# A change to a kernel

A Trainium2 kernel in raw Bass. Each change is traced through the code before it is run; then its result is given, and at the end why.

## The inputs

From the reference program:

~~~python
kernel_name = 'mk_adj_resnorm_d1_adj_r2_c26ffe'
_drawn_inputs = setup_inputs
def setup_inputs(seed: int=0):
    np.random.seed(seed)
    _w = jnp.asarray
    def _rec_inputs():
        import jax
        import jax.numpy as jnp
        _gk = jax.random.key(seed)
        x = 7.22e-05 + 1 * jax.random.normal(jax.random.fold_in(_gk, 1), (128, 64, 512), jnp.float32)
        _a = jax.random.bernoulli(jax.random.fold_in(_gk, 2), 0.125, (128, 64, 64))
        _a = jnp.logical_or(_a, jnp.eye(64, dtype=bool))
        adj = _a.astype(jnp.int32)
        return (x, adj)
    x, adj = _rec_inputs()
    def _L0_gnn_setup():
        import jax, jax.numpy as jnp
        import numpy as np
        import math
        D_MODEL = 512
        N_HEADS = 16
        D_HEAD = D_MODEL // N_HEADS
        B, S = (4, 1024)
        key = jax.random.key(seed)
        ks = jax.random.split(key, 10)
        x = jax.random.normal(ks[0], (B, S, D_MODEL), dtype=jnp.float32)
        mask = jax.random.randint(ks[1], (B, S, S), 0, 2, dtype=jnp.int32)
        eye = jnp.eye(S, dtype=jnp.int32)[None]
        mask = jnp.maximum(mask, eye)
        std = 1.0 / math.sqrt(D_MODEL)
        Wq = jax.random.normal(ks[2], (D_MODEL, D_MODEL), dtype=jnp.float32) * std
        Wk = jax.random.normal(ks[3], (D_MODEL, D_MODEL), dtype=jnp.float32) * std
        Wv = jax.random.normal(ks[4], (D_MODEL, D_MODEL), dtype=jnp.float32) * std
        Wo = jax.random.normal(ks[5], (D_MODEL, D_MODEL), dtype=jnp.float32) * std
        bq = jnp.zeros((D_MODEL,), dtype=jnp.float32)
        bk = jnp.zeros((D_MODEL,), dtype=jnp.float32)
        bv = jnp.zeros((D_MODEL,), dtype=jnp.float32)
        bo = jnp.zeros((D_MODEL,), dtype=jnp.float32)
        return {'x': x, 'mask': mask, 'Wq': Wq, 'bq': bq, 'Wk': Wk, 'bk': bk, 'Wv': Wv, 'bv': bv, 'Wo': Wo, 'bo': bo}
    _L0_gnn_all = _L0_gnn_setup()
    _L0_gnn_in = {k: v for k, v in _L0_gnn_all.items() if k in ('Wq', 'bq', 'Wk', 'bk', 'Wv', 'bv', 'Wo', 'bo')}
    del _L0_gnn_all
    return {'x': x, 'adj': adj, 'L0_gnn_Wq': _L0_gnn_in['Wq'], 'L0_gnn_bq': _L0_gnn_in['bq'], 'L0_gnn_Wk': _L0_gnn_in['Wk'], 'L0_gnn_bk': _L0_gnn_in['bk'], 'L0_gnn_Wv': _L0_gnn_in['Wv'], 'L0_gnn_bv': _L0_gnn_in['bv'], 'L0_gnn_Wo': _L0_gnn_in['Wo'], 'L0_gnn_bo': _L0_gnn_in['bo']}
def setup_inputs(seed=0):
    import zlib
    import numpy as np
    out = dict(_drawn_inputs(seed))
    spreads = {'L0_gnn_bq': (0.0, 0.1),
     'L0_gnn_bk': (0.0, 0.1),
     'L0_gnn_bv': (0.0, 0.1),
     'L0_gnn_bo': (0.0, 0.1)}
    factors = {}
    for name, (base, spread) in spreads.items():
        noise = np.random.default_rng([zlib.crc32(name.encode()), seed]).standard_normal(out[name].shape)
        drawn = base * np.exp(spread * noise) if base else spread * noise
        out[name] = jnp.asarray(drawn.astype(out[name].dtype))
    for name, factor in factors.items():
        out[name] = (out[name] * factor).astype(out[name].dtype)
    return out
~~~

## The kernel

This version passes the check below. Parts that the changes do not touch are left out, as marked.

~~~python
from contextlib import ExitStack
import concourse.bass as bass
from concourse import mybir
F32 = mybir.dt.float32
F32R = mybir.dt.float32r
I32 = mybir.dt.int32
ALU = mybir.AluOpType
ACT = mybir.ActivationFunctionType
AX_X = mybir.AxisListType.X
P = 128
GRAPHS, NODES, D = 128, 64, 512
HEADS = 16
DH = D // HEADS
KC = D // P
HC = P // DH
SQ = 32
TILES = GRAPHS * NODES // P
GT = 4
GROUPS = TILES // GT
SCALE = float(DH) ** -0.5
EPS = 1e-5
MASKED = -3.0e38
DMA = 16
LOOP = 2 * GT
# ... lines 25 to 31 stand in the diff
def attention_kernel(nc, xt_dram, x_dram, adj_dram, w_dram, b_dram, out_dram):
    ctx = ExitStack()
    with ctx:
        def sb(name, shape, dt=F32):
            return ctx.enter_context(nc.sbuf_tensor(name, shape, dt))
        def sem(name):
            return ctx.enter_context(nc.semaphore(name))
        w_hi = [sb(f"w{n}_hi", [P, KC, D], F32R) for n in "qkvo"]
        w_lo = [sb(f"w{n}_lo", [P, KC, D], F32R) for n in "qkvo"]
        x_raw = sb("x_raw", [P, 2, KC, D])
        x_hi = sb("x_hi", [P, 2, KC, D], F32R)
        x_lo = sb("x_lo", [P, 2, KC, D], F32R)
        qt = sb("qt", [P, 2, KC, D])
        kt = sb("kt", [P, 2, KC, D])
        kt_diag = sb("kt_diag", [P, KC, 2, HC, NODES])
# ... lines 47 to 56 stand in the diff
        bv = sb("bv", [P, D])
        bo = sb("bo", [P, D])
        top = sb("top", [P, 2, HEADS])
        total = sb("total", [P, 2, HEADS])
        inverse = sb("inverse", [P, 2, HEADS])
        stats = sb("stats", [P, 2, 6])
        moments = sb("moments", [P, 2, 2])
        shifted = sb("shifted", [P, 2, 1])
        rstd = sb("rstd", [P, 2, 1])
# ... lines 66 to 84 stand in the diff
        w_lo_done = sem("w_lo_done")
        const_done, warm_done = sem("const_done"), sem("warm_done")
        x_hi_done = sem("x_hi_done")
        x_lo_done = sem("x_lo_done")
        q_proj, k_proj = sem("q_proj"), sem("k_proj")
        q_done, k_done = sem("q_done"), sem("k_done")
        bias_done = sem("bias_done")
        v_proj, v_done = sem("v_proj"), sem("v_done")
        first_spread = sem("first_spread")
        spread_done = sem("spread_done")
        zeroed = sem("zeroed")
        scored = sem("scored")
        masked = sem("masked")
        topped = sem("topped")
# ... lines 99 to 103 left out
        squares_done = sem("squares_done")
        pt_done = sem("pt_done")
        mixed = sem("mixed")
        ot_hi_done = sem("ot_hi_done")
        ot_lo_done = sem("ot_lo_done")
        y_proj = sem("y_proj")
        row_biased = sem("row_biased")
        row_added = sem("row_added")
        row_stats = sem("row_stats")
        row_moments = sem("row_moments")
        row_shifted = sem("row_shifted")
        row_rstd = sem("row_rstd")
        row_done = sem("row_done")
        pe_went_on, dve_went_on, pool_went_on = sem("pe_went_on"), sem("dve_went_on"), sem("pool_went_on")
        w_raw = [qt[:, 1], kt[:, 1], row[:, :, :], soft[:, :, :].rearrange("p a (c n) -> p (a c) n", n=D)]
        def by_head(ap):
            return ap.rearrange("p (h k) -> p h k", k=NODES)
        def run_slots(eng, slot, peeled):
            for c in range(GT):
                slot(0, c)
# ... lines 124 to 130 stand in the diff
            ops.tensor_tensor(by_head(soft[:, c % 2, :]), by_head(soft[:, c % 2, :]),
                              inverse[:, c % 2, :].unsqueeze(2).to_broadcast([P, HEADS, NODES]),
                              ALU.mult).then_inc(normed, 1)
        def spread(copy, c, r, chunks):
            f, t = slice(r * DH, (r + 1) * DH), c % GT
            return copy(kt_diag[f, chunks, :, r, :],
                        kt[f, c // GT % 2, chunks, t * P:(t + 1) * P].rearrange("p c (g k) -> p c g k", g=2))
        block = ctx.enter_context(nc.Block())
        @block.sync
        def _(sp):
            def load_x(i, c):
# ... lines 142 to 149 stand in the diff
                sp.dma_start(row[:, c % 4], x_dram[8 * i + c]).then_inc(row_in[c % 4], DMA)
            for kc in range(KC):
                sp.dma_start(w_raw[0][:, kc, :], w_dram[0][:, kc, :]).then_inc(wq_in[kc], DMA)
                sp.dma_start(x_raw[:, 0, kc, :], xt_dram[0, :, kc, :]).then_inc(x0_in[kc], DMA)
            for kc in range(KC):
                sp.dma_start(w_raw[1][:, kc, :], w_dram[1][:, kc, :]).then_inc(wk_in[kc], DMA)
            for dst, src in zip((bq, bk, bv, bo), b_dram):
                sp.dma_start(dst[:, :], src).then_inc(b_in, DMA)
            sp.dma_start(w_raw[2], w_dram[2]).then_inc(w_in[2], DMA)
            load_adj(0, 0)
            load_x(0, GT)
            sp.dma_start(w_raw[3], w_dram[3]).then_inc(w_in[3], DMA)
            sp.wait_ge(x_hi_done, KC)
            sp.wait_ge(x_lo_done, KC)
# ... lines 164 to 184 stand in the diff
        @block.tensor
        def _(pe):
            def split_matmul(out, kc, left_hi, left_lo, right_hi, right_lo):
                nc.tensor.matmul(out, left_hi, right_hi, start=kc == 0, stop=False)
                nc.tensor.matmul(out, left_hi, right_lo, start=False, stop=False)
                return nc.tensor.matmul(out, left_lo, right_hi, start=False, stop=kc == KC - 1)
            def project_v(i, c, kc):
# ... lines 192 to 201 stand in the diff
                    last.then_inc(v_proj, 1)
            def project_q_chunk(i, c, kc, bank):
                buf, m = c // GT % 2, slice(c % GT * P, (c % GT + 1) * P)
# ... lines 205 to 214 stand in the diff
                if c != 3:
                    wait_for(pe, k_done, J)
                if c % GT == 0 and c > 0:
                    pe.wait_ge(x_hi_done, J + GT)
                    pe.wait_ge(x_lo_done, J + GT)
                for kc in range(KC):
                    if c == 0:
                        pe.wait_ge(w_hi_done, KC + kc + 1)
                        pe.wait_ge(w_lo_done, KC + kc + 1)
# ... lines 224 to 238 stand in the diff
            def score(i, c, kc):
                T, buf, t = 8 * i + c, c // GT % 2, c % GT
                if t == 0 and c < LAST:
                    pe.wait_ge(q_done, T + kc + 1)
                elif t % 2 == 0 and c >= LAST:
                    pe.wait_ge(q_done, LAST + t + kc // 2 + 1)
                if c == 0:
                    pe.wait_ge(first_spread, kc + 1)
                elif kc == 0:
                    pe.wait_ge(spread_done, T)
                if kc == 0:
                    wait_for(pe, masked, T - 1)
                for graph in range(2):
                    rows = slice(t * P + graph * NODES, t * P + (graph + 1) * NODES)
                    last = nc.tensor.matmul(
                        psum_s[graph * NODES:(graph + 1) * NODES, c % 2, kc // 2,
                               kc % 2 * HC * NODES:(kc % 2 + 1) * HC * NODES],
                        qt[:, buf, kc, rows], kt_diag[:, kc, graph, :, :].rearrange("p h k -> p (h k)"),
                        start=True, stop=True)
                if kc == KC - 1:
                    last.then_inc(scored, 1)
            def mix(i, c):
# ... lines 261 to 290 stand in the diff
                for kc in range(KC):
                    nc.tensor.matmul(y_bank(c), ot_hi[:, kc, :], w_hi[3][:, kc, :], start=kc == 0, stop=False)
                    nc.tensor.matmul(y_bank(c), ot_hi[:, kc, :], w_lo[3][:, kc, :], start=False, stop=False)
                pe.wait_ge(ot_lo_done, T + 1)
                for kc in range(KC):
                    last = nc.tensor.matmul(y_bank(c), ot_lo[:, kc, :], w_hi[3][:, kc, :],
                                            start=False, stop=kc == KC - 1)
                last.then_inc(y_proj, 1)
            def slot(i, c):
                if c < TILES:
                    score(i, c, 0)
                    score(i, c, 1)
                    score(i, c, 2)
# ... lines 304 to 338 stand in the diff
                pe.wait_ge(w_hi_done, kc + 1)
# ... lines 340 to 347 stand in the diff
                if project == "q":
                    project_q(0, c)
# ... lines 350 to 356 stand in the diff
            def split_x(i, c):
                buf, t = c // GT % 2, c % GT
                if t == 0:
                    act.wait_ge(x_in[buf], DMA * (i + c // GT // 2 + (1 if buf else 0)))
                    if c >= 2 * GT:
                        act.wait_ge(q_proj, 8 * i + c - GT)
                if c >= 2 * GT:
# ... lines 364 to 370 stand in the diff
                    act.wait_ge(scored, J - m - GT)
                nc.scalar.activation(qt[:, buf, m, :], bank, ACT.Identity,
                                     bias=bq[:, m:m + 1], scale=1.0).then_inc(q_done, 1)
            def read_k(i, c, bank=psum_k[:, :]):
                J, buf, m = 8 * i + c, c // GT % 2, c % GT
                act.wait_ge(k_proj, J + 1)
                if c >= 2 * GT:
# ... lines 378 to 391 stand in the diff
                T = 8 * i + c
                act.wait_ge(centred, T + 1)
                nc.scalar.activation(soft[:, c % 2, :], soft[:, c % 2, :], ACT.Exp,
                                     scale=SCALE).then_inc(exped, 1)
            def spread_k(i, c):
                T = 8 * i + c
                act.wait_ge(scored, T)
                if c >= LAST:
                    if c % 2 == 0:
                        act.wait_ge(k_done, LAST + c % GT + 2)
                elif c % GT == 0:
                    act.wait_ge(k_done, T + GT)
                for r in range(HC):
                    last = spread(nc.scalar.copy, c, r, slice(0, KC))
                last.then_inc(spread_done, 1)
            def read_ot(i, c):
# ... lines 408 to 435 stand in the diff
                elif n == 1:
                    act.wait_ge(wk_in[kc], DMA)
                elif kc == 0:
                    act.wait_ge(w_in[n], DMA)
                nc.scalar.copy(w_hi[n][:, kc, :], w_raw[n][:, kc, :]).then_inc(w_hi_done, 1)
            for kc in range(KC):
                split_w(0, kc)
                act.wait_ge(x0_in[kc], DMA)
                nc.scalar.copy(x_hi[:, 0, kc, :], x_raw[:, 0, kc, :]).then_inc(x_hi_done, 1)
            for kc in range(KC):
# ... lines 446 to 459 stand in the diff
                    elif n < 4:
                        split_x(0, GT + part)
                    else:
                        split_w(3, part)
            run_slots(act, slot, 3)
        @block.vector
        def _(dve):
            def split_x(i, c):
                buf, rows = c // GT % 2, slice(c % GT * P, (c % GT + 1) * P)
                dve.wait_ge(x_hi_done, 8 * i + c + 1)
                nc.vector.tensor_tensor(x_lo[:, buf, :, rows], x_raw[:, buf, :, rows],
                                        x_hi[:, buf, :, rows].bitcast(F32), ALU.subtract).then_inc(x_lo_done, 1)
            def read_v(i, c):
                T = 8 * i + c
                dve.wait_ge(v_proj, T + 1)
                wait_for(dve, mixed, T - 1)
                nc.vector.tensor_tensor(v[:, c % 2, :], psum_v[:, :], bv[:, :], ALU.add).then_inc(v_done, 1)
            def mask(i, c):
                T = 8 * i + c
                if c % GT == 0:
                    dve.wait_ge(bias_done, 2 * i + c // GT + 1)
                dve.wait_ge(scored, T + 1)
                wait_for(dve, pt_done, T - 1)
                nc.vector.tensor_tensor(
                    by_head(soft[:, c % 2, :]),
                    psum_s[:, c % 2].rearrange("p b (h k) -> p (b h) k", k=NODES),
                    bias[:, c // GT % 2, c % GT, :].unsqueeze(1).to_broadcast([P, HEADS, NODES]),
                    ALU.add).then_inc(masked, 1)
                dve.wait_ge(masked, T + 1)
                nc.vector.tensor_reduce(top[:, c % 2, :], by_head(soft[:, c % 2, :]), AX_X,
                                        ALU.max).then_inc(topped, 1)
            def transpose(i, c):
# ... lines 492 to 506 stand in the diff
                T = 8 * i + c
                dve.wait_ge(exped, T + 1)
                nc.vector.tensor_reduce(total[:, c % 2, :], by_head(soft[:, c % 2, :]), AX_X,
                                        ALU.add).then_inc(summed, 1)
                dve.wait_ge(summed, T + 1)
                nc.vector.reciprocal(inverse[:, c % 2, :], total[:, c % 2, :]).then_inc(inverted, 1)
            def split_ot(i, c):
# ... lines 514 to 524 stand in the diff
                dve.wait_ge(row_biased, T + 1)
                nc.vector.tensor_tensor(row[:, c % 4, :], y_bank(c), row[:, c % 4, :],
                                        ALU.add).then_inc(row_added, 1)
                dve.wait_ge(row_added, T + 1)
                nc.vector.bn_stats(stats[:, c % 2, :], row[:, c % 4, :]).then_inc(row_stats, 1)
                dve.wait_ge(row_stats, T + 1)
                dve.sem_inc(dve_went_on, 1)
                nc.vector.bn_aggr(moments[:, c % 2, :], stats[:, c % 2, :]).then_inc(row_moments, 1)
            def norm_row(i, c):
                T = 8 * i + c
                dve.wait_ge(row_rstd, T + 1)
# ... lines 536 to 568 stand in the diff
                                        w_hi[n][:, kc, :].bitcast(F32), ALU.subtract).then_inc(w_lo_done, 1)
            nc.vector.memset(w_hi[3][:, 0, :].bitcast(F32), 0.0).then_inc(warm_done, 1)
            for kc in range(KC):
                split_w(0, kc)
                dve.wait_ge(x_hi_done, kc + 1)
                nc.vector.tensor_tensor(x_lo[:, 0, kc, :], x_raw[:, 0, kc, :],
                                        x_hi[:, 0, kc, :].bitcast(F32), ALU.subtract).then_inc(x_lo_done, 1)
            def spread_first(kc):
                dve.wait_ge(k_done, kc + 1)
                for r in range(HC):
                    last = spread(nc.vector.tensor_copy, 0, r, slice(kc, kc + 1))
                last.then_inc(first_spread, 1)
            for kc in range(KC):
                split_w(1, kc)
            dve.wait_ge(zeroed, 1)
            spread_first(0)
            for kc in range(KC):
                split_w(2, kc)
            spread_first(1)
            dve.wait_ge(b_in, DMA * 4)
            for c in range(GT, 2 * GT):
                split_x(0, c)
            for half in range(2):
                spread_first(2 + half)
                split_w(3, 2 * half)
                split_w(3, 2 * half + 1)
            dve.wait_ge(w_lo_done, 4 * KC)
# ... lines 596 to 608 stand in the diff
                pool.wait_ge(row_in[c % 4], DMA * (2 * i + c // 4 + 1))
                nc.gpsimd.tensor_tensor(row[:, c % 4, :], row[:, c % 4, :], bo[:, :],
                                        ALU.add).then_inc(row_biased, 1)
            def centre(i, c):
                pool.wait_ge(topped, 8 * i + c + 1)
                nc.gpsimd.tensor_tensor(by_head(soft[:, c % 2, :]), by_head(soft[:, c % 2, :]),
                                        top[:, c % 2, :].unsqueeze(2).to_broadcast([P, HEADS, NODES]),
                                        ALU.subtract).then_inc(centred, 1)
            def make_rstd(i, c):
                T = 8 * i + c
                pool.wait_ge(row_moments, T + 1)
                nc.gpsimd.tensor_tensor(shifted[:, c % 2, :], moments[:, c % 2, 1:2], eps[:, :],
                                        ALU.add).then_inc(row_shifted, 1)
                pool.wait_ge(row_shifted, T + 1)
                nc.gpsimd.tensor_tensor(rstd[:, c % 2, :], shifted[:, c % 2, :], minus_half[:, :],
                                        ALU.pow).then_inc(row_rstd, 1)
# ... lines 625 to 638 stand in the diff
            pool.wait_ge(const_done, 1)
            make_bias(0, 0)
            pool.wait_ge(b_in, DMA * 4)
            run_slots(pool, slot, 1)
_SHAPES = {"xt": (GROUPS, P, KC, D), "x": (TILES, P, D), "adj": (GROUPS, P, GT, NODES)}
def kernel(x, adj, L0_gnn_Wq, L0_gnn_bq, L0_gnn_Wk, L0_gnn_bk, L0_gnn_Wv, L0_gnn_bv, L0_gnn_Wo, L0_gnn_bo):
    import numpy as np
    import concourse.bacc as bacc
    from concourse.bass_utils import run_bass_kernel_spmd
    x, adj = np.asarray(x), np.asarray(adj)
    rows = x.reshape(TILES, P, D)
    arrays = {
        "xt": np.ascontiguousarray(x.reshape(GROUPS, GT * P, KC, P).transpose(0, 3, 2, 1)),
        "x": np.ascontiguousarray(rows),
        "adj": np.ascontiguousarray(adj.reshape(GROUPS, GT, P, NODES).transpose(0, 2, 1, 3)),
    }
    for name, w in zip("qkvo", (L0_gnn_Wq, L0_gnn_Wk, L0_gnn_Wv, L0_gnn_Wo)):
        arrays["w" + name] = np.ascontiguousarray(np.asarray(w).reshape(KC, P, D).transpose(1, 0, 2))
    for name, b in zip("qkvo", (L0_gnn_bq, L0_gnn_bk, L0_gnn_bv, L0_gnn_bo)):
        b = np.asarray(b)
        arrays["b" + name] = np.ascontiguousarray(b.reshape(KC, P).T if name in "qk" else b.reshape(1, D))
# ... lines 660 to 663 left out
    out = nc.dram_tensor("out_rows", (TILES, P, D), F32, kind="ExternalOutput").ap()
    by_feature = [dram[f"in_b{n}"] for n in "qk"]
    on_all_rows = [dram[f"in_b{n}"].to_broadcast([P, D]) for n in "vo"]
# ... lines 667 to 669 left out
    return result.results[0]["out_rows"].reshape(GRAPHS, NODES, D)
~~~

## The check

Each version is built for the chip and then run in the instruction-level simulator with its race detector on. The run must end, and the outputs must be finite and agree with the reference within bounds. A version can fail by a data race, a semaphore race, a deadlock, NaN or inf, wrong values, a read of memory that it has not written, or a refusal by the build. The simulator fills memory that was never written with NaN and refuses most reads of bytes that still belong to an earlier tile.

## Change 1, to the kernel above

~~~diff
--- before.py
+++ after.py
@@ -25,7 +25,7 @@
 START = [("k", 0), ("q", 2), ("k", 1), ("q", 3), ("k", 2), ("k", 3)]
 LAST = TILES - GT
 UNITS = {LAST - 4: (0, 1), LAST - 3: (2,), LAST - 2: (3,), LAST - 1: (4, 5), LAST: (6,), LAST + 1: (7,)}
-WARM_START, WARM_PT, WARM_OT, WARM_LAST_PT = 9, 20, 7, 6
+WARM_START, WARM_LAST_PT = 9, 8
 def wait_for(eng, sem, count):
     if not isinstance(count, int) or count > 0:
         eng.wait_ge(sem, count)
@@ -47,10 +47,10 @@
         v = sb("v", [P, 2, D])
         row = sb("row", [P, 4, D])
         soft = sb("soft", [P, 2, HEADS * NODES])
-        pt = sb("pt", [P, HEADS, NODES])
+        pt = sb("pt", [P, HEADS, P])
         ot_hi = sb("ot_hi", [P, KC, P], F32R)
         ot_lo = sb("ot_lo", [P, KC, P], F32R)
-        adj = sb("adj", [P, 2, GT, NODES], I32)
+        adj = sb("adj", [P, GT, NODES], I32)
         bias = sb("bias", [P, 2, GT, NODES])
         bq = sb("bq", [P, KC])
         bk = sb("bk", [P, KC])
@@ -66,19 +66,19 @@
         eps = sb("eps", [P, 1])
         minus_half = sb("minus_half", [P, 1])
         psum_s = ctx.enter_context(nc.psum_tensor("psum_s", [P, 2, 2, D], F32))
-        psum_o = ctx.enter_context(nc.psum_tensor("psum_o", [P, 2, D], F32))
+        psum_ot = ctx.enter_context(nc.psum_tensor("psum_ot", [P, D], F32))
+        psum_y = ctx.enter_context(nc.psum_tensor("psum_y", [P, D], F32))
         psum_v = ctx.enter_context(nc.psum_tensor("psum_v", [P, D], F32))
         psum_k = ctx.enter_context(nc.psum_tensor("psum_k", [P, D], F32))
-        psum_y, psum_q = psum_o[:, 0], psum_o[:, 1]
         def y_bank(c):
-            return {TILES - 2: psum_v[:, :], TILES - 1: psum_k[:, :]}.get(c, psum_y)
+            return {TILES - 2: psum_k, TILES - 1: psum_v}.get(c, psum_y)[:, :]
         wq_in = [sem(f"wq_in{n}") for n in range(KC)]
         wk_in = [sem(f"wk_in{n}") for n in range(KC)]
         x0_in = [sem(f"x0_in{n}") for n in range(KC)]
         w_in = {2: sem("wv_in"), 3: sem("wo_in")}
         b_in = sem("b_in")
         x_in = [sem("x_in0"), sem("x_in1")]
-        adj_in = [sem("adj_in0"), sem("adj_in1")]
+        adj_in = sem("adj_in")
         row_in = [sem(f"row_in{n}") for n in range(4)]
         stored = [sem(f"stored{n}") for n in range(4)]
         w_hi_done = sem("w_hi_done")
@@ -124,7 +124,7 @@
             with eng.Fori(0, (GROUPS - 1 - peeled) // 2) as i:
                 for c in range(GT, GT + LOOP):
                     slot(i, c)
-            for c in range(TILES - peeled * GT, TILES + 2):
+            for c in range(TILES - peeled * GT, TILES + 3):
                 slot(0, c)
         def norm(eng, ops, i, c):
             eng.wait_ge(inverted, 8 * i + c + 1)
@@ -142,8 +142,7 @@
                 g, buf = 2 * i + c // GT, c // GT % 2
                 sp.dma_start(x_raw[:, buf], xt_dram[g]).then_inc(x_in[buf], DMA)
             def load_adj(i, c):
-                g, buf = 2 * i + c // GT, c // GT % 2
-                sp.dma_start(adj[:, buf], adj_dram[g]).then_inc(adj_in[buf], DMA)
+                sp.dma_start(adj[:, :, :], adj_dram[2 * i + c // GT]).then_inc(adj_in, DMA)
             def load_row(i, c):
                 if c >= 4:
                     sp.wait_ge(stored[c % 4], DMA * (2 * i + c // 4))
@@ -164,21 +163,20 @@
             load_x(0, 2 * GT)
             sp.wait_ge(w_hi_done, 3 * KC)
             sp.wait_ge(w_lo_done, 3 * KC)
-            load_row(0, 0)
             def slot(i, c):
                 T = 8 * i + c
                 if c % GT == 0 and c < TILES - GT:
-                    wait_for(sp, bias_done, 2 * i + c // GT)
+                    sp.wait_ge(bias_done, 2 * i + c // GT + 1)
                     load_adj(i, c + GT)
                 if c % GT == 0 and c < TILES - 3 * GT:
                     sp.wait_ge(x_hi_done, T + 2 * GT)
                     sp.wait_ge(x_lo_done, T + 2 * GT)
                     load_x(i, c + 3 * GT)
-                if c < TILES - 1:
-                    load_row(i, c + 1)
-                if c >= 2:
-                    sp.wait_ge(row_done, T - 1)
-                    sp.dma_start(out_dram[T - 2], row[:, (c - 2) % 4]).then_inc(stored[(c - 2) % 4], DMA)
+                if c < TILES:
+                    load_row(i, c)
+                if c >= 3:
+                    sp.wait_ge(row_done, T - 2)
+                    sp.dma_start(out_dram[T - 3], row[:, (c - 3) % 4]).then_inc(stored[(c - 3) % 4], DMA)
             run_slots(sp, slot, 3)
             for n in range(4):
                 sp.wait_ge(stored[n], DMA * TILES // 4)
@@ -192,10 +190,14 @@
                 T, buf, at = 8 * i + c, c // GT % 2, slice(c % GT * P, (c % GT + 1) * P)
                 if kc == 0:
                     if c == 0:
-                        pe.wait_ge(k_done, KC)
                         pe.wait_ge(w_hi_done, 3 * KC)
                         pe.wait_ge(w_lo_done, 3 * KC)
-                    wait_for(pe, v_done, T)
+                    if c <= LAST - GT:
+                        pe.wait_ge(q_done, T + GT)
+                    elif len(UNITS.get(c - 1, ())) > 1:
+                        pe.wait_ge(q_done, LAST + UNITS[c - 1][1] // 2 + 1)
+                    else:
+                        pe.wait_ge(v_done, T)
                 last = split_matmul(psum_v[:, :], kc, x_hi[:, buf, kc, at], x_lo[:, buf, kc, at],
                                     w_hi[2][:, kc, :], w_lo[2][:, kc, :])
                 if kc == KC - 1:
@@ -205,10 +207,12 @@
                 return split_matmul(bank, kc, w_hi[0][:, kc, m], w_lo[0][:, kc, m],
                                     x_hi[:, buf, kc, :], x_lo[:, buf, kc, :])
             def project_q(i, c):
-                if c < 2 * GT:
+                if c < GT:
                     pe.wait_ge(q_done, c)
+                else:
+                    pe.wait_ge(v_done, 8 * i + c - GT + 1)
                 for kc in range(KC):
-                    last = project_q_chunk(i, c, kc, psum_q)
+                    last = project_q_chunk(i, c, kc, psum_v[:, :])
                 last.then_inc(q_proj, 1)
             def project_k(i, c, bank=psum_k[:, :]):
                 J, buf, m = 8 * i + c, c // GT % 2, slice(c % GT * P, (c % GT + 1) * P)
@@ -224,15 +228,14 @@
                     last = split_matmul(bank, kc, w_hi[1][:, kc, m], w_lo[1][:, kc, m],
                                         x_hi[:, buf, kc, :], x_lo[:, buf, kc, :])
                 last.then_inc(k_proj, 1)
-            def project_unit(n):
+            def project_unit(n, bank):
                 buf, half, w, proj = LAST // GT % 2, n // 4 * 2 * P, 1 - n % 2, (k_proj, q_proj)[n % 2]
                 if n == 0:
                     pe.wait_ge(x_hi_done, TILES)
                     pe.wait_ge(x_lo_done, TILES)
-                pe.wait_ge((q_done, k_done)[n % 2], LAST + (n + 1) // 2)
                 for m in (n // 2 % 2 * 2, n // 2 % 2 * 2 + 1):
                     for kc in range(KC):
-                        last = split_matmul(psum_k[:, m % 2 * 2 * P:(m % 2 + 1) * 2 * P], kc,
+                        last = split_matmul(bank[:, m % 2 * 2 * P:(m % 2 + 1) * 2 * P], kc,
                                             w_hi[w][:, kc, m * P:(m + 1) * P], w_lo[w][:, kc, m * P:(m + 1) * P],
                                             x_hi[:, buf, kc, half:half + 2 * P], x_lo[:, buf, kc, half:half + 2 * P])
                 last.then_inc(proj, 1)
@@ -261,30 +264,22 @@
                 T = 8 * i + c
                 pe.wait_ge(pt_done, T + 1)
                 pe.wait_ge(v_done, T + 1)
-                if c < TILES - 1:
-                    wait_for(pe, row_added, T)
-                if c == 0:
-                    pe.wait_ge(q_done, GT + 2)
-                elif c < LAST - GT:
-                    pe.wait_ge(q_done, T + GT + 1)
                 pe.sem_inc(pe_went_on, 1)
-                for kc in range(KC):
-                    for r in range(HC):
-                        h = kc * HC + r
-                        for graph in range(2):
-                            keys = slice(graph * NODES, (graph + 1) * NODES)
-                            last = nc.tensor.matmul(
-                                psum_o[r * DH:(r + 1) * DH, graph, kc * NODES:(kc + 1) * NODES],
-                                v[keys, c % 2, h * DH:(h + 1) * DH], pt[keys, h, :],
-                                start=True, stop=True)
+                for h in range(HEADS):
+                    r, kc = h % HC, h // HC
+                    last = nc.tensor.matmul(psum_ot[r * DH:(r + 1) * DH, kc * P:(kc + 1) * P],
+                                            v[:, c % 2, h * DH:(h + 1) * DH], pt[:, h, :],
+                                            start=True, stop=True)
                 last.then_inc(mixed, 1)
             def project_out(i, c):
                 T = 8 * i + c
                 pe.wait_ge(ot_hi_done, T + 1)
-                if c < TILES - 2:
-                    pe.wait_ge(ot_lo_done, T + 1)
-                elif c == TILES - 2:
+                if c == TILES - 2:
+                    pe.wait_ge(q_done, TILES)
+                elif c == TILES - 1:
                     pe.wait_ge(v_done, TILES)
+                else:
+                    wait_for(pe, row_added, T)
                 if c == 0:
                     pe.wait_ge(w_hi_done, 4 * KC)
                     pe.wait_ge(w_lo_done, 4 * KC)
@@ -304,35 +299,27 @@
                     project_v(i, c, 0)
                     project_v(i, c, 1)
                     score(i, c, 3)
-                if c == 1:
-                    project_q(0, 1 + GT)
-                elif 2 <= c <= TILES and c != TILES - 1:
-                    if c == TILES:
-                        keep_warm(WARM_LAST_PT)
-                    mix(i, c - 1)
-                if c < TILES:
                     project_v(i, c, 2)
                     project_v(i, c, 3)
-                if c == 1:
-                    mix(0, 0)
-                elif c == TILES - 1:
-                    pe.wait_ge(q_done, TILES)
-                    keep_warm(WARM_PT)
-                    mix(0, c - 1)
-                    keep_warm(WARM_OT)
+                if 2 <= c <= TILES + 1:
+                    project_out(i, c - 2)
                 if c < LAST - GT:
                     project_k(i, c + GT)
-                elif len(UNITS.get(c, ())) > 1:
-                    project_unit(UNITS[c][0])
-                if 1 <= c <= TILES:
-                    project_out(i, c - 1)
-                if c < LAST - GT and c != 1:
                     project_q(i, c + GT)
                 elif c in UNITS:
-                    project_unit(UNITS[c][-1])
+                    n = UNITS[c][0]
+                    pe.wait_ge((q_done, k_done)[n % 2], LAST + (n + 1) // 2)
+                    project_unit(n, psum_k)
+                    if len(UNITS[c]) > 1:
+                        pe.wait_ge(v_done, c + 1)
+                        project_unit(UNITS[c][1], psum_v)
+                if c == TILES:
+                    keep_warm(WARM_LAST_PT)
+                if 1 <= c <= TILES:
+                    mix(i, c - 1)
             def keep_warm(count):
                 for _ in range(count):
-                    nc.tensor.matmul(psum_k[:, :], w_hi[3][:, 0, 0:P], w_hi[3][:, 0, :], start=True, stop=True)
+                    nc.tensor.matmul(psum_v[:, :], w_hi[3][:, 0, 0:P], w_hi[3][:, 0, :], start=True, stop=True)
             pe.wait_ge(warm_done, 1)
             keep_warm(WARM_START)
             for kc in range(KC):
@@ -340,8 +327,8 @@
                 pe.wait_ge(w_lo_done, kc + 1)
                 pe.wait_ge(x_hi_done, kc + 1)
                 pe.wait_ge(x_lo_done, kc + 1)
-                first = project_q_chunk(0, 0, kc, psum_q)
-                second = project_q_chunk(0, 1, kc, psum_y)
+                first = project_q_chunk(0, 0, kc, psum_v[:, :])
+                second = project_q_chunk(0, 1, kc, psum_ot[:, :])
             first.then_inc(q_proj, 1)
             second.then_inc(q_proj, 1)
             for project, c in START:
@@ -350,7 +337,7 @@
                 elif c < 3:
                     project_k(0, c)
                 else:
-                    project_k(0, c, psum_v[:, :])
+                    project_k(0, c, psum_ot[:, :])
             run_slots(pe, slot, 3)
         @block.scalar
         def _(act):
@@ -364,7 +351,7 @@
                     act.wait_ge(v_proj, 8 * i + c - 2 * GT + 1)
                 rows = slice(t * P, (t + 1) * P)
                 nc.scalar.copy(x_hi[:, buf, :, rows], x_raw[:, buf, :, rows]).then_inc(x_hi_done, 1)
-            def read_q(i, c, bank=psum_q):
+            def read_q(i, c, bank=psum_v[:, :]):
                 J, buf, m = 8 * i + c, c // GT % 2, c % GT
                 act.wait_ge(q_proj, J + 1)
                 if c >= 2 * GT:
@@ -378,14 +365,14 @@
                     act.wait_ge(scored, J - m - GT)
                 nc.scalar.activation(kt[:, buf, m, :], bank, ACT.Identity,
                                      bias=bk[:, m:m + 1], scale=1.0).then_inc(k_done, 1)
-            def read_unit(n):
+            def read_unit(n, bank):
                 buf, half = LAST // GT % 2, n // 4 * 2 * P
                 to, b, proj, done = ((kt, bk, k_proj, k_done), (qt, bq, q_proj, q_done))[n % 2]
                 act.wait_ge(proj, LAST + n // 2 + 1)
                 act.wait_ge(scored, LAST - GT)
                 for m in (n // 2 % 2 * 2, n // 2 % 2 * 2 + 1):
                     last = nc.scalar.activation(
-                        to[:, buf, m, half:half + 2 * P], psum_k[:, m % 2 * 2 * P:(m % 2 + 1) * 2 * P],
+                        to[:, buf, m, half:half + 2 * P], bank[:, m % 2 * 2 * P:(m % 2 + 1) * 2 * P],
                         ACT.Identity, bias=b[:, m:m + 1], scale=1.0)
                 last.then_inc(done, 1)
             def exp(i, c):
@@ -408,28 +395,24 @@
                 T = 8 * i + c
                 act.wait_ge(mixed, T + 1)
                 wait_for(act, y_proj, T)
-                nc.scalar.copy(ot_hi[:, :, :].rearrange("p c (b q) -> p b c q", b=2),
-                               psum_o[:, :, 0:KC * NODES].rearrange("p b (c q) -> p b c q", q=NODES)
-                               ).then_inc(ot_hi_done, 1)
+                nc.scalar.copy(ot_hi[:, :, :].rearrange("p c q -> p (c q)"), psum_ot[:, :]).then_inc(ot_hi_done, 1)
             def slot(i, c):
-                if c == 1:
-                    read_q(0, 1 + GT)
-                if c == TILES - 1:
-                    exp(0, c)
-                if 1 <= c <= TILES:
-                    read_ot(i, c - 1)
                 if c < TILES - 2 * GT:
                     split_x(i, c + 2 * GT)
-                if c < TILES - 1:
+                if c < TILES:
                     exp(i, c)
                 if c < LAST - GT:
                     read_k(i, c + GT)
+                elif c in UNITS:
+                    read_unit(UNITS[c][0], psum_k)
                 if c < TILES - 1:
                     spread_k(i, c + 1)
-                if c < LAST - GT and c != 1:
+                if c < LAST - GT:
                     read_q(i, c + GT)
-                for n in UNITS.get(c, ()):
-                    read_unit(n)
+                elif len(UNITS.get(c, ())) > 1:
+                    read_unit(UNITS[c][1], psum_v)
+                if 1 <= c <= TILES:
+                    read_ot(i, c - 1)
             def split_w(n, kc):
                 if n == 0:
                     act.wait_ge(wq_in[kc], DMA)
@@ -446,14 +429,14 @@
                 split_w(1, kc)
             act.wait_ge(b_in, DMA * 4)
             read_q(0, 0)
-            read_q(0, 1, psum_y)
+            read_q(0, 1, psum_ot[:, :])
             for n, (project, c) in enumerate(START):
                 if project == "q":
                     read_q(0, c)
                 elif c < 3:
                     read_k(0, c)
                 else:
-                    read_k(0, c, psum_v[:, :])
+                    read_k(0, c, psum_ot[:, :])
                 for part in (n % 2 * 2, n % 2 * 2 + 1):
                     if n < 2:
                         split_w(2, part)
@@ -492,15 +475,16 @@
                 T = 8 * i + c
                 dve.wait_ge(normed, T + 1)
                 wait_for(dve, mixed, T)
-                nc.vector.transpose(pt[:, :, :].rearrange("p h q -> p (h q)"),
-                                    soft[:, c % 2, :]).then_inc(squares_done, 1)
+                for graph in range(2):
+                    own = slice(graph * NODES, (graph + 1) * NODES)
+                    last = nc.vector.transpose(pt[own, :, own], by_head(soft[own, c % 2, :]))
+                last.then_inc(squares_done, 1)
                 dve.wait_ge(squares_done, T + 1)
                 for q0 in range(0, P, SQ):
                     half = q0 // SQ % 2
                     k0 = q0 + SQ * (1 - 2 * half)
                     keys = slice((1 - half) * SQ, (2 - half) * SQ)
-                    queries = slice(half * SQ, (half + 1) * SQ)
-                    last = nc.vector.transpose(pt[k0:k0 + SQ, :, queries],
+                    last = nc.vector.transpose(pt[k0:k0 + SQ, :, q0:q0 + SQ],
                                                by_head(soft[q0:q0 + SQ, c % 2, :])[:, :, keys])
                 last.then_inc(pt_done, 1)
             def sum_up(i, c):
@@ -514,11 +498,9 @@
                 T = 8 * i + c
                 dve.wait_ge(ot_hi_done, T + 1)
                 wait_for(dve, y_proj, T)
-                nc.vector.tensor_tensor(
-                    ot_lo[:, :, :].rearrange("p c (b q) -> p b c q", b=2),
-                    psum_o[:, :, 0:KC * NODES].rearrange("p b (c q) -> p b c q", q=NODES),
-                    ot_hi[:, :, :].rearrange("p c (b q) -> p b c q", b=2).bitcast(F32),
-                    ALU.subtract).then_inc(ot_lo_done, 1)
+                nc.vector.tensor_tensor(ot_lo[:, :, :].rearrange("p c q -> p (c q)"), psum_ot[:, :],
+                                        ot_hi[:, :, :].rearrange("p c q -> p (c q)").bitcast(F32),
+                                        ALU.subtract).then_inc(ot_lo_done, 1)
             def add_row(i, c):
                 T = 8 * i + c
                 dve.wait_ge(y_proj, T + 1)
@@ -536,33 +518,23 @@
                 nc.vector.tensor_scalar(row[:, c % 4, :], row[:, c % 4, :], moments[:, c % 2, 0:1],
                                         rstd[:, c % 2, :], ALU.subtract, ALU.mult).then_inc(row_done, 1)
             def slot(i, c):
+                if c < TILES:
+                    mask(i, c)
+                    read_v(i, c)
+                if 1 <= c < TILES:
+                    transpose(i, c - 1)
+                if c < TILES:
+                    sum_up(i, c)
                 if c == TILES - 1:
-                    mask(0, c)
-                    transpose(0, c - 1)
-                    sum_up(0, c)
                     norm(dve, nc.vector, 0, c)
-                    read_v(0, c)
                     split_ot(0, c - 1)
                     transpose(0, c)
-                    norm_row(0, c - 2)
-                    add_row(0, c - 1)
-                    return
-                if c < TILES:
-                    mask(i, c)
-                if 1 <= c <= TILES:
+                if c >= 3:
+                    norm_row(i, c - 3)
+                if 2 <= c <= TILES + 1:
+                    add_row(i, c - 2)
+                if 1 <= c <= TILES and c != TILES - 1:
                     split_ot(i, c - 1)
-                if c < TILES:
-                    read_v(i, c)
-                if c >= 2:
-                    norm_row(i, c - 2)
-                if c < TILES - 2 * GT:
-                    split_x(i, c + 2 * GT)
-                if c < TILES:
-                    sum_up(i, c)
-                if 1 <= c <= TILES:
-                    add_row(i, c - 1)
-                if c < TILES - 2:
-                    transpose(i, c)
             def split_w(n, kc):
                 dve.wait_ge(w_hi_done, n * KC + kc + 1)
                 nc.vector.tensor_tensor(w_lo[n][:, kc, :], w_raw[n][:, kc, :],
@@ -596,13 +568,20 @@
             run_slots(dve, slot, 3)
         @block.gpsimd
         def _(pool):
+            def split_x(i, c):
+                buf, rows = c // GT % 2, slice(c % GT * P, (c % GT + 1) * P)
+                if c == 2 * GT:
+                    pool.wait_ge(x_lo_done, c)
+                pool.wait_ge(x_hi_done, 8 * i + c + 1)
+                nc.gpsimd.tensor_tensor(x_lo[:, buf, :, rows], x_raw[:, buf, :, rows],
+                                        x_hi[:, buf, :, rows].bitcast(F32), ALU.subtract).then_inc(x_lo_done, 1)
             def make_bias(i, c):
                 g, buf = 2 * i + c // GT, c // GT % 2
-                pool.wait_ge(adj_in[buf], DMA * (i + c // GT // 2 + 1))
+                pool.wait_ge(adj_in, DMA * (g + 1))
                 if c >= 2 * GT:
                     pool.wait_ge(masked, 4 * g - GT)
                 pool.sem_inc(pool_went_on, 1)
-                nc.gpsimd.tensor_scalar(bias[:, buf], adj[:, buf], 0.0, MASKED, ALU.is_equal,
+                nc.gpsimd.tensor_scalar(bias[:, buf], adj[:, :, :], 0.0, MASKED, ALU.is_equal,
                                         ALU.mult).then_inc(bias_done, 1)
             def add_bo(i, c):
                 T = 8 * i + c
@@ -625,14 +604,17 @@
             def slot(i, c):
                 if c < TILES:
                     centre(i, c)
+                if c < TILES - 2 * GT:
+                    split_x(i, c + 2 * GT)
                 if c % GT == 1 and c < TILES - GT:
                     make_bias(i, c + GT)
                 if c < TILES - 1:
                     norm(pool, nc.gpsimd, i, c)
-                if 1 <= c <= TILES:
-                    make_rstd(i, c - 1)
+                if 2 <= c <= TILES + 1:
+                    make_rstd(i, c - 2)
                 if c < TILES:
                     add_bo(i, c)
+            nc.gpsimd.memset(pt[:, :, :], 0.0)
             nc.gpsimd.memset(kt_diag[:, :, :, :, :], 0.0).then_inc(zeroed, 1)
             nc.gpsimd.memset(eps[:, :], EPS)
             nc.gpsimd.memset(minus_half[:, :], -0.5).then_inc(const_done, 1)
~~~

### Trace

**Step 1, the hunks in order.**
1. Warm-up constants become `WARM_START, WARM_LAST_PT = 9, 8`.
2. `pt` grows to `[P, HEADS, P]`; `adj` loses its second buffer.
3. `psum_o` is replaced by `psum_ot` and `psum_y`; the last y banks become `psum_k` (62) and `psum_v` (63); there is one `adj_in`.
4. `run_slots` tail runs to `TILES + 3`.
5. SP: adj, row loads and stores are re-timed.
6. PE: `project_v`, `project_q` and units share `psum_v`; `mix` covers both graphs in one matmul per head; `project_out` lags by two slots.
7. ACT: bank names and slot order change.
8. DVE: transposes write a block-diagonal `pt`, the slot is reordered, and `split_x` leaves the slot.
9. Pool: gains `split_x` in its slot, single-buffer `make_bias`, later `make_rstd`, and a memset of `pt`.

**Step 2, space.** PSUM: `psum_s` takes 4 banks and the four others one each, so 8 of 8. SBUF grows by 4096 for `pt` and shrinks by 1024 for `adj`. The sum is about 196,100 bytes per partition, against about 212,992 usable. It fits.

**Step 3, `psum_v`.** Can `project_v(T)` overwrite an unread q? Slot T-1 wrote q for J = T+3, and its read raises `q_done` to T+4, which is exactly `pe.wait_ge(q_done, T + GT)`. T=0 waits 4; T=30 waits 34; T=56 waits 60. In the tail, 57 waits q_done 61 (unit 1) and 60 waits 63 (unit 5). The others wait `v_done` T. In the other direction, `project_q(c+4)` waits `v_done` T+1. Both hazards are covered.

**Step 4, `psum_k` and the units.** Unit 0 waits q_done 60. ACT reads k 59 before q 59 in slot 55, and the Trainium skill's PSUM page describes the ScalarE queue as strict FIFO. Unit 2 waits q_done 61, 3 waits k_done 62, 4 waits q_done 62, 6 waits 63, 7 waits k_done 64. Each follows the reader of the previous `psum_k` contents. Units 1 and 5 wait `v_done` 57 and 60 for `psum_v`. `project_out(62)` waits q_done 64, after unit 7.

**Step 5, `keep_warm` at slot 64.** It writes `psum_v` before `mix(63)` waits v_done 64. Could `read_v(63)` still be reading? The preceding `project_out(62)` waits ot_lo_done 63. `split_ot(62)` sits after `read_v(63)` on the FIFO VectorE queue in slot 63, so the bank has been read.

**Step 6, `psum_ot`.** It first holds q 1, then k 3. `project_q(0, 2)` waits q_done 2 before k 3 is written. `score(0, 0, 3)` waits first_spread 4, hence k_done 4, before `mix(0)`. In slot T, `project_out(T-2)` waits ot_hi_done and ot_lo_done T-1, then `mix(T-1)` writes. `psum_y` is held by `wait_for(pe, row_added, T)`.

**Step 7, `pt`.** Off-diagonal blocks stay zero from `memset(pt)`, followed on Pool by the `kt_diag` memset that raises `zeroed`; DVE waits for `zeroed` first. For q0=0 the second pass writes keys 32..63, queries 0..31; for q0=96 it writes rows 64..95, columns 96..127. Both lie inside their graph. Reuse waits `mixed` T.

**Step 8, adj and rows.** SP waits `bias_done` g+1 before loading group g+1, so the single `adj` buffer has been consumed and only one adj DMA is in flight. `load_row(c)` waits for the store of c-4, issued in slot c-1. `make_rstd(c-2)` needs `add_row(c-2)` in DVE slot c, and `norm_row(c-3)` needs rstd from Pool slot c-1. No cycle appears.

**Step 9, Pool `split_x`, first trips.** In slot 0 it handles tile 8, waits `x_lo_done` 8 (DVE raises 4+4), then `x_hi_done` 9. That orders the two incrementing engines. `x_hi_done` 9 itself comes after ACT's wait on the old buffer's projections, so `x_lo` may be rewritten.

**Step 10, Pool `split_x`, last trips.** Does the guard stop at T=55? The guard is `if c < TILES - 2 * GT:`, that is `c < 56`. Inside the `Fori`, c is only 4..11 and T is 8i+c, so the guard is always true there. It works only if the loop itself ends by T=55.

Pool calls `run_slots(pool, slot, 1)`, outside every hunk. The trip count is (16 - 1 - 1)//2 = 7, so i = 0..6 and T = 4..59; the tail starts at 64 - 4 = 60. ACT and DVE use peeled 3: (16 - 1 - 3)//2 = 6 trips, T = 4..51, tail from 52. There the guard sees the real tile number.

At i=6, c=7 (T=55), Pool splits tile 63 and waits 8·6+15+1 = 64. At i=6, c=8 (T=56), it calls `split_x(6, 16)` and waits `x_hi_done` ≥ 48+16+1 = 65.

**Step 11, can `x_hi_done` reach 65?** ACT raises it 4 times for group 0, 4 times for tiles 4..7, and once in each slot 0..55: 4+4+56 = 64. The ACT tail guard stops at c=56. No other printed line increments it, and no tiles exist beyond 63. Pool waits for ever in slot 56, after `centre(56)` and before `norm(56)`.

**Step 12, spread of the stall.** `normed` never reaches 57. DVE slot 57 stops in `transpose(56)`. `pt_done` 57 never comes, so PE stops at `mix(56)`. SP stops on `row_done`. Moving `split_x` from DVE (peeled 3) to Pool (peeled 1) made the bound wrong. `make_bias` needs only T < 60, so peeled 1 suited it.

**Step 13, weighing.** The traced bank and buffer reuses have covering waits. The unsatisfied count at T=56 depends on no timing and is certain on every schedule. The forecast is that the version deadlocks, with Pool waiting for `x_hi_done` 65 while the total is 64.

Verdict before the run: it deadlocks (chance of passing: 3 in 100).

### Result

The version deadlocked.

~~~text
DeadlockException: Deadlock detected!
simulate(): machine quiescent with 11 timeline(s) still parked — deadlock:
  The program has branches, so an instruction said to be still to come may never run.
  Core 0: PL is stuck at I-4095 (TensorTensor, kernel.py:576): x_hi_done (Sem130) is 64 and must be >= 65. Everything found on this core that adds to it has run; ACT I-2881 (TensorCopy, kernel.py:353) is the last in program order.
  Core 0: DVE is stuck at I-3674 (EventSemaphore, just before kernel.py:480): normed (Sem149) is 56 and must be >= 57. PL I-4011 (TensorTensor, kernel.py:131) adds 1 on each pass of its loop, and PL is stuck in that loop at I-4095; 11 more instructions would add to it.
  Core 0: PE is stuck at I-1963 (EventSemaphore, just before kernel.py:270): pt_done (Sem151) is 56 and must be >= 57. DVE I-3681 (StreamTranspose, kernel.py:487) would add 1, but comes 6 instructions after I-3674, where DVE is stuck; 7 more instructions would add to it.
  Core 0: ACT is stuck at I-2918 (Activation, kernel.py:3
~~~

## Trying a fix

Steps 10 and 11 found this fault. PL's line is `split_x(6, 16)` waiting `x_hi_done` >= 65 at 64, set by `run_slots(pool, slot, 1)`. DVE's `normed` 56 against 57 and PE's `pt_done` 56 against 57 follow. The message is cut in ACT's line.

~~~diff
--- before.py
+++ after.py
@@ -622,5 +622,5 @@
             make_bias(0, 0)
             pool.wait_ge(b_in, DMA * 4)
-            run_slots(pool, slot, 1)
+            run_slots(pool, slot, 3)
 _SHAPES = {"xt": (GROUPS, P, KC, D), "x": (TILES, P, D), "adj": (GROUPS, P, GT, NODES)}
 def kernel(x, adj, L0_gnn_Wq, L0_gnn_bq, L0_gnn_Wk, L0_gnn_bk, L0_gnn_Wv, L0_gnn_bv, L0_gnn_Wo, L0_gnn_bo):
~~~

With peeled 3, Pool loops six times over T = 4..51 and its tail starts at 52. There `c < TILES - 2 * GT` stops after c = 55, whose wait is `x_hi_done` 64. The tail also runs `make_bias` at 53 and 57, with adj counts 15 and 16. The space is unchanged. The risk is a tail fault hidden until now; the recounted unit, bank and row waits all close. Chance of passing: 92 in 100.

The patched version passed the check.

The run confirms the repair: all 64 tiles are split, and with peeled 3 no second fault appeared in the tail. It does not show the patched version on a chip, where it was not run. The patch cures the fault and adds no wait. It gives up only one looped trip on Pool, whose eight slots are now unrolled. Moving `split_x` back to DVE would also end the stall, but would undo that part of the change.

## Why change 1 failed

A Python guard on `c` is a tile bound only outside the `Fori`, so the loop must end before the first tile that the guard excludes. The rule comes from `run_slots`, which passes the same small `c` on every trip. Before the change DVE made this split under peeled 3, which protected it.

A chip would hang too: the printed increments fall one short of the wait, whatever the timing.

The trace in hindsight. Steps 10 and 11 decided it, and the message shows both of their numbers. Step 12's DVE and PE stops match as well. Its SP stop on `row_done` is not in the part of the message shown, but follows from `norm_row(54)` sitting in DVE slot 57, behind the stuck `transpose(56)`. The bank, row and `pt` reuses of steps 3 to 9 are unchanged in the patched version, whose run raised no objection to them. The trace named no second fault.

To carry over. When work guarded by a bound on the slot index moves to another engine, check that engine's own peel count: inside the hardware loop the index stays small and the guard cannot stop it. Compare the last looped tile with the guard, and the largest wait with the total of increments.
